# A change to a kernel

A Trainium2 kernel in raw Bass. Each change is traced through the code before it is run; then its result is given, and at the end why.

## The inputs

From the reference program:

~~~python
kernel_name = 'mk_gnn_ffn_d1_gnn_r8_2a9615'
~~~

The reference program's inputs, by name, type and shape:

~~~text
x: float32 [1250, 1024]
src: int32 [20000]
dst: int32 [20000]
edge_type_8: int32 [20000]
L0_gnn_weight: float32 [8, 1024, 1024]
L0_gnn_root: float32 [1024, 1024]
L0_gnn_bias: float32 [1024]
L0_gnn_w_gate: float32 [2048, 1024]
L0_gnn_b_gate: float32 [1024]
L0_ffn_weight: float32 [1024, 1024]
L0_ffn_gamma: float32 [1024]
L0_ffn_beta: float32 [1024]
~~~

## The kernel

This version passes the check below. Parts that the changes do not touch are left out, as marked.

~~~python
import contextlib
from contextlib import ExitStack
import concourse.bass as bass
from concourse import mybir
F32, F32R = mybir.dt.float32, mybir.dt.float32r
F16, BF16, I32 = mybir.dt.float16, mybir.dt.bfloat16, mybir.dt.int32
ALU = mybir.AluOpType
ACT = mybir.ActivationFunctionType
AX = mybir.AxisListType
P = 128
N, D, R, E = 1250, 1024, 8, 20000
TP = 125
NT = N // TP
KT = D // P
H = 512
NH = D // H
EC = E // TP
PAIRS = (E + NT * (2 * P - 1)) // (2 * P)
CH = 2 * PAIRS
AHEAD = 4
GS = 2 * AHEAD
CHX = CH + GS
STG = 4
NB = 5
LN_EPS = 1e-5
MAGIC = 1.5 * 2.0 ** 23
assert PAIRS % AHEAD == 0 and EC % NB == 0
def build(nc, x, src, dst, etype, wall, bias, bgate, wffn, gamma, beta, out):
    ctx = ExitStack()
    with ctx:
        def sb(name, shape, dt):
            return ctx.enter_context(nc.sbuf_tensor(name, shape, dt))
        def sem(name):
            return ctx.enter_context(nc.semaphore(name))
        y_dram = [nc.dram_tensor(f"y_dram{j}", [R * N, H], F32, kind="Internal").ap() for j in range(NH)]
        rz_dram = nc.dram_tensor("rz_dram", [2 * NH * N, H], F32, kind="Internal").ap()
        agg_dram = nc.dram_tensor("agg_dram", [N, H], F32, kind="Internal").ap()
        inv_dram = nc.dram_tensor("inv_dram", [P * NT * R, 1], F32, kind="Internal").ap()
        tern_dram = nc.dram_tensor("tern_dram", [KT * P, D], BF16, kind="Internal").ap()
        y2_dram = nc.dram_tensor("y2_dram", [N, D], F32, kind="Internal").ap()
        xn_dram = nc.dram_tensor("xn_dram", [N, D], F32, kind="Internal").ap()
        xt_hi = sb("xt_hi", [P, KT, N], F32R)
        xt_lo = sb("xt_lo", [P, KT, N], F32R)
        w_hi = sb("w_hi", [P, 2, KT, H], F32R)
        w_lo = sb("w_lo", [P, 2, KT, H], F32R)
        w_stage = sb("w_stage", [P, STG, H], F32)
# ... lines 47 to 65 left out
        def bank(name):
            return ctx.enter_context(nc.psum_tensor(name, [P, H], F32))
# ... lines 68 to 74 left out
        MB = len(mb)
        big = agg[:, :, :].rearrange("p t c -> p (t c)")
        gbig = gath[:, :, :].rearrange("p s c -> p (s c)")
        T = [big[:, i * D:(i + 1) * D] for i in range(5)]
        G = [gbig[:, i * D:(i + 1) * D] for i in range(3)]
        EV = evict[:, :, :].rearrange("p s c -> p (s c)")
        X0, X1 = extra[:, 0:D], extra[:, D:2 * D]
        gslot = [gath[:, i, :] for i in range(6)] + [extra[:, i * H:(i + 1) * H] for i in range(2)]
        U_left = [extra[:, i * H:(i + 1) * H] for i in (2, 3, 0, 1)]
# ... lines 84 to 86 left out
        xl_ready = sem("xl_ready")
        tr_ready = sem("tr_ready")
        tr_hi = sem("tr_hi")
        tr_lo = sem("tr_lo")
# ... lines 91 to 93 left out
        oh_tile = sem("oh_tile")
        rank_ready = sem("rank_ready")
        rank_used = sem("rank_used")
        s_wf = [sem("s_wf0"), sem("s_wf1")]
        wf_used = sem("wf_used")
        tern_ready = sem("tern_ready")
        tern_t = sem("tern_t")
        tern_c = sem("tern_c")
        tern_st = [sem("tern_st0"), sem("tern_st1")]
        part_in = sem("part_in")
        part_out = sem("part_out")
        w_landed = [sem(f"w_landed{i}") for i in range(STG)]
        w_first = [sem(f"w_first{k}") for k in range(KT)]
        w_hi_done = sem("w_hi_done")
        w_lo_done = sem("w_lo_done")
        y_ready = sem("y_ready")
        y_free = sem("y_free")
        y_stored = [sem("y_stored0"), sem("y_stored1")]
        oh_ready = sem("oh_ready")
        oh_used = sem("oh_used")
        eq_ready = sem("eq_ready")
        idx_ready = sem("idx_ready")
        s_inv = sem("s_inv")
        scratch_free = sem("scratch_free")
        agg_set = sem("agg_set")
        agg_out = sem("agg_out")
        icopy = sem("icopy")
        icopy_seen = sem("icopy_seen")
        g_landed = [sem(f"g_landed{i}") for i in range(GS)]
        gw_landed = [sem(f"gw_landed{i}") for i in range(GS)]
        msg_hi_done = sem("msg_hi_done")
        msg_lo_done = sem("msg_lo_done")
        agg_mm = sem("agg_mm")
        agg_added = sem("agg_added")
        root_added = sem("root_added")
        ul_in = sem("ul_in")
# ... lines 130 to 134 left out
        a_in = [sem("a_in0"), sem("a_in1")]
        x_in = [sem("x_in0"), sem("x_in1")]
        z_in = [sem("z_in0"), sem("z_in1")]
        y2_out = [sem("y2_out0"), sem("y2_out1")]
        xn_out = [sem("xn_out0"), sem("xn_out1")]
        s_nm = sem("s_nm")
        th_done = sem("th_done")
        xl2_ready = sem("xl2_ready")
        base_step = sem('base_step')
        base_ready = sem("base_ready")
        s_bc = sem("s_bc")
        gate_ready = [sem("gate_ready0"), sem("gate_ready1")]
        gate_taken = sem("gate_taken")
        y2_ready = sem("y2_ready")
# ... lines 149 to 165 left out
        C16 = NT * EC
        cumT, cumI = big[:, 0:C16], big[:, C16:2 * C16]
        rankV = big[0:TP, 2 * C16:3 * C16]
        g16 = gbig[0:TP, :].bitcast(BF16)
        oh_t, low_tri, ones_b = g16[:, 0:C16], g16[:, C16:C16 + 128], g16[:, C16 + 128:C16 + 256]
        G2b = T[2]
        tern_out = [T[3].bitcast(BF16)[:, q * D:(q + 1) * D] for q in range(2)]
        big16 = big[0:TP, :].bitcast(F16)
        w_all = idx_all[:, 1, :].bitcast(F32)
        OHW = NB * (P + 2 * CH + CH + TP + 3 + NT * R)
        def batch_slot(s):
            at, res = s * OHW, []
            for w in (P, 2 * CH, CH, TP + 3, NT * R):
                res.append(big16[:, at:at + NB * w].rearrange("p (c w) -> p c w", c=NB))
                at += NB * w
            return res
        batches = [batch_slot(0), batch_slot(1)]
        tern_v = [gbig.bitcast(BF16)[:, i * D:(i + 1) * D] for i in range(6)] + \
                 [T[4].bitcast(BF16)[:, i * D:(i + 1) * D] for i in range(2)]
        tern_w = [q.bitcast(BF16).rearrange("p (o k c) -> p o k c", o=KT // 2, k=KT) for q in (big[:, D:3 * D], gbig[:, 0:2 * D])]
        WS = w_stage[:, :, :].rearrange("p s c -> p (s c)")
        A = [G[0], G[1]]
        Xx = [G[2], T[0]]
        Rr = [T[1], T[2]]
        Zz = [T[3], T[4]]
        Xn = [WS[:, 0:D], WS[:, D:2 * D]]
        Xe = [Xn[0], Xn[1], Xx[0]]
        Ze = [Zz[0], Zz[1], Xx[1]]
        E_ORDER = [NT - 2, NT - 1] + list(range(NT - 2))
        exb, evb = extra[:, :].bitcast(BF16), EV.bitcast(BF16)
        Qb = [exb[:, 0:D], exb[:, D:2 * D], exb[:, 2 * D:3 * D]]
        qT = [q[:, 0:KT * TP].rearrange("p (k n) -> p k n", k=KT) for q in (exb[:, 3 * D:4 * D], evb[:, 0:D])]
        XA = T + G + [X0, X1]
        TRANSPOSE_AT = {(0, 1): 1, (1, 5): 2, (2, 3): 3, (3, 3): 4, (4, 5): 5, (5, 1): 6, (5, 5): 7, (6, 1): 8, (6, 5): 9}
        LN_GROUPS = ((0, 2), (2, 5), (5, NT))
        first_stage = [w_stage[:, 2, :], w_stage[:, 3, :], evict[:, 0, :], evict[:, 1, :]] + [w_stage[:, k, :] for k in range(STG)]
        cntt, capt, base, delta_t, cap_i, tmp10 = (sm[:, 10 * i:10 * i + 10] for i in range(6))
        one_rstd = capt
        smc = lambda i: sm[:, 60 + i:61 + i]
        nmean = amax
# ... lines 206 to 211 left out
        outscale, gms = smc(2), smc(3)
        rows = lambda ap, t: ap[t * TP:(t + 1) * TP, :]
        rz_v = rz_dram.rearrange("(u n) c -> n u c", u=2 * NH)
        f = lambda ap: ap.bitcast(F32)
        pairs_b1 = [0] + [2 if m % 4 == 3 and m < 32 else 1 for m in range(1, 4 * NT - 3)] + [0] * 3
        pairs_c1 = [0] * 2 + [3, 2] * (NT - 1)
        pairs_c2 = [3, 2] * (NT - 2) + [3] + [0] * 3
        assert 2 * sum(pairs_b1) == PAIRS and sum(pairs_c1) + sum(pairs_c2) == PAIRS
        LOOPS = (
            (0, 1, 2, None, None),
# ... lines 222 to 225 left out
        ROOT_R = 17
        def stored(u):
            return (u - 1 if isinstance(u, int) and u > ROOT_R else u) * NT
        def loop(eng, iters):
            return eng.Fori(0, iters) if iters > 1 else contextlib.nullcontext(0)
        def sorts(n, s, m):
            return n == 2 and s * NT + m < EC // NB // 2
        block = ctx.enter_context(nc.Block())
        def with_pairs(n, s, m):
            pairs = LOOPS[n][3]
            if pairs is None:
                return []
            at = sum(pairs[:s * NT + m])
            return range(at, at + pairs[s * NT + m])
        def with_chunks(n, s, m):
            pairs = with_pairs(n, s, m)
            if not pairs:
                return []
            first, last = 2 * pairs[0], 2 * (pairs[-1] + 1)
            if LOOPS[n][4] == 1:
                if len(pairs) == 2:
                    first -= 1
                elif last < 2 * sum(LOOPS[n][3]):
                    last -= 1
            return range(first, last)
        def places(count):
            return PLACES.get(count, [KT - 1 - (count - 1 - q) * 6 // count for q in range(count)])
        PLACES = {5: (2, 3, 5, 6, 7)}
        def before(n):
            return sum(lp[1] * sum(lp[3]) for lp in LOOPS[:n] if lp[3] and lp[4] == LOOPS[n][4])
        def lo_half(dve, n0, t):
            for h in range(2):
                dve.wait_ge(tr_hi, n0 + h + 1)
                dst3 = (xt_lo[:, 4 * h:4 * h + 4, t * TP:(t + 1) * TP])
                hi3 = f(xt_hi[:, 4 * h:4 * h + 4, t * TP:(t + 1) * TP])
                dve.tensor_tensor(dst3, tb[h][:, 0:4 * TP].rearrange("p (k n) -> p k n", k=4), hi3,
                                  ALU.subtract).then_inc(tr_lo, 1)
        @block.sync
        def _(sp):
            def load_w(g, k):
                sp.dma_start(w_stage[:, k % STG, :], wall[g * P:(g + 1) * P, :]).then_inc(w_landed[k % STG], 16)
            def load_x(t):
                sp.dma_start(XA[t][0:TP, :], rows(x, t)).then_inc(s_x[t], 16)
            def load_first(k):
                if k >= 6:
                    sp.wait_ge(w_lo_done, k - 5)
                sp.dma_start(first_stage[k], wall[k * P:(k + 1) * P, :]).then_inc(w_first[k], 16)
            for t in range(2):
# ... lines 274 to 283 left out
            for n, (first, iters, units, _, half) in enumerate(LOOPS):
                table, t0 = ((y_dram[0], 0), (y_dram[1], 8), (rz_dram, 16))[0 if first < 8 else 1 if first < 16 else 2]
                with loop(sp, iters) as i:
                    for s in range(units):
                        u = i * units + (first + s)
                        for m in range(NT):
                            if m < KT:
                                sp.wait_ge(w_lo_done, u * KT + (KT + m - STG + 1))
                                sp.dma_start(w_stage[:, m % STG, :], wall[bass.ds(u * (KT * P) + (KT + m) * P, P), :]
                                             ).then_inc(w_landed[m % STG], 16)
                            if n == 0 and s == 0 and m == 7:
                                sp.wait_ge(tr_lo, 2 * NT)
                                for a, t in ((src, ei[0]), (dst, ei[1]), (etype, ex[11].bitcast(I32))):
# ... lines 297 to 301 left out
                            if (n, s, m) == (5, 0, 4):
                                sp.wait_ge(u_summed, 16)
                                for t in range(2):
                                    sp.dma_start(U_left[t][0:TP, :], rz_dram[t * TP:(t + 1) * TP, :]).then_inc(ul_in, 16)
                            if (n, s) == (5, 1) and m >= 6:
                                sp.wait_ge(w_lo_done, 21 * KT + m - 6 - STG + 1)
                                load_w(21 * KT + m - 6, m - 6)
                            if (n, s, m) == (5, 1, 8):
                                sp.wait_ge(agg_added, 2 * PAIRS + MB)
                                for t in (2, 3):
                                    sp.dma_start(U_left[t][0:TP, :], rz_dram[t * TP:(t + 1) * TP, :]).then_inc(ul2_in, 16)
                                sp.dma_start(rz_dram[N:2 * N, :].rearrange("(t p) c -> p t c", p=TP), agg[0:TP, :, :]
                                             ).then_inc(ur_out, 16)
                            if n == 1 and s == 1 and m < KT:
                                sp.wait_ge(tern_c, m + 1)
                                sp.dma_start(tern_dram[m * P:(m + 1) * P, :], tern_out[m % 2]
                                             ).then_inc(tern_st[m % 2], 16)
            for k in range(STG, KT):
                sp.wait_ge(w_lo_done, 21 * KT + k - STG + 1)
                load_w(21 * KT + k, k)
            def load_u(t):
                sp.dma_start(A[t % 2][0:TP, :].rearrange("p (u c) -> p u c", u=2), rz_v[t * TP:(t + 1) * TP, 0:2, :]
                             ).then_inc(a_in[t % 2], 16)
            sp.wait_ge(ur_out, 16)
            for t in range(NT + 2):
                s = t % 2
                if t < NT:
                    if t >= 2:
                        sp.wait_ge(base_ready, t - 1)
                        load_u(t)
                        sp.wait_ge(y2_ready, 2 * (t - 1))
                    elif t == 1:
                        sp.wait_ge(th_done, 2)
                        sp.wait_ge(tr_ready, 2 * NT + 4)
                    sp.dma_start(Xx[s][0:TP, :], rows(x, t)).then_inc(x_in[s], 16)
                if 2 <= t < NT:
                    sp.wait_ge(y2_ready, 2 * (t - 1))
                    sp.dma_start(rows(y2_dram, t - 2), Zz[s][0:TP, :]).then_inc(y2_out[s], 16)
                    sp.wait_ge(y2_out[s], 16 * (t // 2))
                    sp.wait_ge(n_ready, t - 1)
                if t < NT:
                    sp.dma_start(Zz[s][0:TP, :].rearrange("p (u c) -> p u c", u=2), rz_v[t * TP:(t + 1) * TP, 2:4, :]
                                 ).then_inc(z_in[s], 16)
                if 2 <= t < NT:
                    sp.wait_ge(xn_ready, t - 1)
                    sp.dma_start(rows(xn_dram, t - 2), Xn[s][0:TP, :]).then_inc(xn_out[s], 16)
            def load_y(v):
                if v >= 3:
                    sp.wait_ge(o_out[v % 3], 16 * (v // 3))
                sp.dma_start(Ze[v % 3][0:TP, :], rows(y2_dram, E_ORDER[v])).then_inc(ze_in[v % 3], 16)
            ternary = tern_dram.rearrange("(o p) c -> p o c", p=P)
            sp.wait_ge(base_ready, NT)
            sp.wait_ge(xl2_ready, NT)
            sp.dma_start(tern_w[1].rearrange("p o k c -> p o (k c)"), ternary[:, 4:8, :]).then_inc(s_tern, 16)
            sp.wait_ge(y2_ready, 2 * NT)
            for q in range(2):
                sp.wait_ge(y2_out[q], 16 * (NT // 2 - 1))
                sp.wait_ge(xn_out[q], 16 * (NT // 2 - 1))
            sp.dma_start(Xe[2][0:TP, :], rows(xn_dram, E_ORDER[2])).then_inc(xe_in[2], 16)
            sp.dma_start(tern_w[0].rearrange("p o k c -> p o (k c)"), ternary[:, 0:4, :]).then_inc(s_tern, 16)
            load_y(2)
            for v in range(NT):
                sp.wait_ge(f_done, 2 * (v + 1))
                sp.dma_start(rows(out, E_ORDER[v]), Ze[v % 3][0:TP, :]).then_inc(o_out[v % 3], 16)
                if v + 3 < NT:
                    load_y(v + 3)
# ... lines 368 to 370 left out
        def _(pe):
            def transpose_tile(src_tile, n0):
                for h in range(2):
                    if n0 + h >= 2:
                        pe.wait_ge(tr_lo, n0 + h - 1)
                    for q in range(4):
                        ins = pe.transpose(tb[h][:, q * TP:(q + 1) * TP],
                                           src_tile[0:TP, (4 * h + q) * P:(4 * h + q + 1) * P], ident[0:TP, 0:TP])
                    ins.then_inc(tr_ready, 1)
            def transpose_u(t):
                for h, part in enumerate((U_left[t][0:TP, :], agg[0:TP, t, :])):
                    pe.wait_ge(tr_lo, 2 * NT + 2 * t + h - 1)
                    for q in range(4):
                        ins = pe.transpose(tb[h][:, q * TP:(q + 1) * TP], part[:, q * P:(q + 1) * P], ident[0:TP, 0:TP])
                    ins.then_inc(tr_ready, 1)
            def ranks():
                w2 = 2 * EC
                pe.wait_ge(s_const, 7)
                pe.wait_ge(oh_tile, 1)
                for q in range(NT // 2):
                    for n, tri, m in ((2 * q, ones_b, P), (2 * q + 1, low_tri, TP)):
                        if n >= 2:
                            pe.wait_ge(rank_used, n - 1)
                        pe.matmul(ab[n % 2][0:m, 0:w2], tri[:, 0:m], oh_t[:, q * w2:(q + 1) * w2], start=True, stop=True
                                  ).then_inc(rank_ready, 1)
            def chunk(c, e, pair, b):
                pe.wait_ge(msg_lo_done, c + 1)
                if e == 0:
                    pe.wait_ge(agg_added, pair + 1)
                pe.matmul(mb[b][0:TP, :], onehot[:, e, 0:TP], msg_hi[:, e, :], start=e == 0, stop=False)
                pe.matmul(mb[b][0:TP, :], onehot[:, e, 0:TP], msg_lo[:, e, :], start=False, stop=e == 1
                          ).then_inc(agg_mm, 1)
            def sort_batch(b, s):
                ohl, rhs, _, ohlow, oh80 = batches[s]
                pe.wait_ge(oh_ready, b + 1)
                for c in range(NB):
                    end = c == NB - 1
                    pe.matmul(perm_b[:, 0:2 * CH], ohl[:, c, :], rhs[:, c, :], start=False, stop=end, skip_group_check=True)
                    ins = pe.matmul(cnt_b[0:TP, 0:NT * R], ohlow[:, c, 0:TP], oh80[:, c, :], start=False, stop=end,
                                    skip_group_check=True)
                ins.then_inc(oh_used, 1)
            def products(bank_j, s, k, m):
                xh, xl = xt_hi[:, k, m * TP:(m + 1) * TP], xt_lo[:, k, m * TP:(m + 1) * TP]
                o = bank_j[0:TP, :]
                pe.matmul(o, xh, w_hi[:, s, k, :], start=k == 0, stop=False)
                pe.matmul(o, xh, w_lo[:, s, k, :], start=False, stop=False)
                return pe.matmul(o, xl, w_hi[:, s, k, :], start=False, stop=k == KT - 1)
            pe.wait_ge(s_const, 5)
            for n, (first, iters, units, pairs, half) in enumerate(LOOPS):
                with loop(pe, iters) as i:
                    for s in range(units):
                        for m in range(NT):
# ... lines 423 to 440 left out
                            for k in range(KT):
                                if m == 0:
                                    pe.wait_ge(w_lo_done, u * KT + (k + 1))
                                ins = products(yb[m % 2], s % 2, k, m)
                                if k == KT - 1:
                                    ins.then_inc(y_ready, 1)
                                for c in gaps.get(k, []):
                                    chunk(*c)
                                if n == 0 and s == 0 and (m, k) in TRANSPOSE_AT:
                                    t = TRANSPOSE_AT[m, k]
                                    pe.wait_ge(xl_ready, t + 1)
                                    transpose_tile(XA[t], 2 * t)
                            if n == 0 and (s, m) == (1, 3):
                                ranks()
                            if n == 1 and s == 1 and m < KT:
                                pe.wait_ge(tern_ready, m + 1)
                                if m >= 2:
# ... lines 458 to 461 left out
                                ins.then_inc(tern_t, 1)
                            if n == 1 and (s, m) == (1, NT - 1):
                                z = idx_all[:, :, :].rearrange("p a c -> p (a c)").bitcast(F16)
                                pe.matmul(perm_b[:, 0:2 * CH], z[:, 0:P], z[:, 0:2 * CH], start=True, stop=True)
                                pe.matmul(cnt_b[0:TP, 0:NT * R], z[:, 0:TP], z[:, 0:NT * R], start=True, stop=True)
                            if sorts(n, s, m):
                                sort_batch(i * (EC // NB // 2) + (s * NT + m), m % 2)
                            if (n, s) == (5, 1) and m in (7, 8):
                                pe.wait_ge(ul_in, 32)
                                pe.wait_ge(agg_added, 2 * PAIRS + MB)
                                transpose_u(m - 7)
            def gate(t, j):
                pe.wait_ge(tr_lo, 2 * NT + 2 * (t + 1))
                if t >= 2:
                    pe.wait_ge(gate_taken, 2 * (t - 2) + j + 1)
                for k in range(KT):
                    if t == 0:
                        pe.wait_ge(w_lo_done, (20 + j) * KT + k + 1)
                    ins = products(gb[t % 2][j], j, k, t)
                ins.then_inc(gate_ready[j], 1)
            def transpose_a(t):
                pe.wait_ge(a_in[t % 2], 16 * (t // 2))
                transpose_tile(A[t % 2], 2 * NT + 2 * t)
            pe.wait_ge(y_free, stored(20) + 2)
            pe.wait_ge(ul2_in, 32)
            for t in (2, 3):
                transpose_u(t)
            for t, j in ((0, 0), (1, 0), (0, 1), (1, 1)):
                gate(t, j)
            for t in range(2, NT):
                gate(t, 0)
                if 2 < t < NT - 1:
                    transpose_a(t + 1)
                gate(t, 1)
            def transpose_q(t):
                pe.wait_ge(q_ready, t + 1)
                if t >= 2:
                    pe.wait_ge(qt_done, t - 1)
                else:
                    pe.wait_ge(tr_lo, 4 * NT)
                tbb = tb[t % 2][:, :].bitcast(BF16)
                for k in range(KT):
                    ins = pe.transpose(tbb[:, k * P:k * P + TP], Qb[t % 3][0:TP, k * P:(k + 1) * P], ident_b[0:TP, 0:TP])
                ins.then_inc(qt_ready, 1)
# ... lines 506 to 521 left out
        def _(act):
            def tr_half(n, t, h):
                act.wait_ge(tr_ready, n + 1)
                act.activation(xt_hi[:, 4 * h:4 * h + 4, t * TP:(t + 1) * TP],
                               tb[h][:, 0:4 * TP].rearrange("p (k n) -> p k n", k=4), ACT.Copy).then_inc(tr_hi, 1)
            def w_split_hi(landed, s, k):
                act.wait_ge(w_landed[k % STG], landed)
                act.activation(w_hi[:, s, k, :], w_stage[:, k % STG, :], ACT.Copy).then_inc(w_hi_done, 1)
            def first_hi(k):
                act.wait_ge(w_first[k], 16)
                act.activation(w_hi[:, 0, k, :], first_stage[k], ACT.Copy).then_inc(w_hi_done, 1)
            def sqrt_group(g):
                t0, t1 = LN_GROUPS[g]
                act.wait_ge(sd_ready, g + 1)
                act.activation(mv[0:TP, t0:t1, 1], mv[0:TP, t0:t1, 1], ACT.Sqrt).then_inc(sd_done, 1)
# ... lines 537 to 546 left out
            for n, (first, iters, units, pairs, half) in enumerate(LOOPS):
                with loop(act, iters) as i:
                    for s in range(units):
                        u = i * units + (first + s)
                        for m in range(NT):
# ... lines 552 to 559 left out
                            def next_weights():
                                if 1 <= m <= KT:
                                    k = m - 1
                                    if k == 0 and first + s > 0:
                                        act.wait_ge(y_ready, u * NT)
                                    w_split_hi(u * 32 + 16 * (k // STG + 1), (s + 1) % 2, k)
# ... lines 566 to 582 left out
                            if (n, s) != (4, 1):
                                act.wait_ge(y_ready, u * NT + (m + 1))
                                if n == 0 and s == 0 and m == 0:
                                    act.wait_ge(w_lo_done, 4)
                                if n > 0 or s > 0 or m > 1:
                                    act.wait_ge(y_stored[m % 2], stored(u) * 8 + 16 * (m // 2))
                                act.activation(evict[0:TP, m % 2, :], yb[m % 2][0:TP, :], ACT.Copy).then_inc(y_free, 1)
                            if (n, s) == (5, 1) and m in (7, 8):
                                for h in range(2):
                                    tr_half(2 * NT + 2 * (m - 7) + h, m - 7, h)
                            if n == 1 and s == 1 and m < KT:
                                act.wait_ge(tern_t, m + 1)
                                if m >= 2:
                                    act.wait_ge(tern_st[m % 2], 16 * (m // 2))
                                act.activation(tern_out[m % 2], tb[m % 2][:, :].bitcast(BF16), ACT.Copy
                                               ).then_inc(tern_c, 1)
            def tanh(t):
                s = t % 2
                if t >= 2:
                    act.wait_ge(y2_ready, 2 * (t - 1))
                    act.wait_ge(a_in[s], 16 * (t // 2))
                    act.activation(Rr[s][0:TP, :], A[s][0:TP, :], ACT.Tanh).then_inc(th_done, 1)
                else:
                    act.wait_ge(ur_out, 16)
                    act.wait_ge(tr_ready, 2 * NT + 8)
                    for h, part in enumerate((U_left[t][0:TP, :], agg[0:TP, t, :])):
                        ins = act.activation(Rr[s][0:TP, h * H:(h + 1) * H], part, ACT.Tanh)
                    ins.then_inc(th_done, 1)
                act.wait_ge(th_done, t + 1)
                act.wait_ge(x_in[s], 16 * (t // 2 + 1))
                act.wait_ge(s_nm, 1)
                act.activation(A[s][0:TP, :], Xx[s][0:TP, :], ACT.Identity, bias=nmean[0:TP, t:t + 1],
                               scale=mv[0:TP, t, 1:2])
                act.activation(Xx[s][0:TP, :], Xx[s][0:TP, :], ACT.Identity, bias=nmean[0:TP, t:t + 1],
                               scale=one_rstd[0:TP, t:t + 1]).then_inc(xl2_ready, 1)
            act.wait_ge(y_ready, 20 * NT)
            for t in (2, 3):
                for h in range(2):
                    tr_half(2 * NT + 2 * t + h, t, h)
                for k in range(2 * (t - 2), 2 * (t - 1)):
                    w_split_hi(16 * (20 * 2 + k // STG + 1), 1, k)
            for k in range(4, KT):
                w_split_hi(16 * (20 * 2 + k // STG + 1), 1, k)
            for t in range(2):
                tanh(t)
            for t in range(NT):
                act.wait_ge(sd_ready, len(LN_GROUPS) + t + 1)
                act.activation(sm[0:TP, 0:1], sm[0:TP, 0:1], ACT.Sqrt).then_inc(sd_done, 1)
                if t + 2 < NT:
                    if t >= 2:
                        for h in range(2):
                            tr_half(2 * NT + 2 * (t + 2) + h, t + 2, h)
                    tanh(t + 2)
            for t in range(NT):
                act.wait_ge(qt_ready, t + 1)
                if t >= 2:
                    act.wait_ge(f_ready, 2 * (t - 1))
                act.activation(qT[t % 2], tb[t % 2][:, :].bitcast(BF16).rearrange("p (k n) -> p k n", k=KT)[:, :, 0:TP],
                               ACT.Copy).then_inc(qt_done, 1)
                if t + 3 < NT:
                    act.wait_ge(q_ready, t + 1)
                    act.dma_start(Xe[t % 3][0:TP, :], rows(xn_dram, E_ORDER[t + 3])).then_inc(xe_in[t % 3], 16)
        @block.vector
        def _(dve):
            steps = [0]
            def done(ins):
                steps[0] += 1
                ins.then_inc(s_dve, 1)
                dve.wait_ge(s_dve, steps[0])
            dve.sem_inc(agg_added, MB)
            def row_stats(tile, mean_var, wait=True):
                for h in range(2):
                    done(dve.bn_stats(stats[0:TP, h, :], tile[:, h * H:(h + 1) * H]))
                done(dve.bn_aggr(mean_var, stats[0:TP, 0:2, :].rearrange("p a b -> p (a b)")))
            def normalise(t):
                dve.tensor_scalar(XA[t][0:TP, :], XA[t][0:TP, :], mv[0:TP, t, 0:1], mv[0:TP, t, 1:2], ALU.subtract, ALU.mult
                                  ).then_inc(xl_ready, 1)
            def statistics(t):
                dve.wait_ge(s_x[t], 16)
                row_stats(XA[t][0:TP, :], mv[0:TP, t, :])
            def roots(g):
                t0, t1 = LN_GROUPS[g]
                dve.tensor_scalar(mv[0:TP, t0:t1, 1], mv[0:TP, t0:t1, 1], LN_EPS, None, ALU.add).then_inc(sd_ready, 1)
                dve.wait_ge(sd_done, g + 1)
                done(dve.reciprocal(mv[0:TP, t0:t1, 1], mv[0:TP, t0:t1, 1]))
                for t in range(t0, t1):
                    normalise(t)
            def split_x(t):
                lo_half(dve, 2 * t, t)
# ... lines 672 to 703 left out
            for q in range(NT // 2):
                for n, dest, m in ((2 * q, cumT, P), (2 * q + 1, rankV, TP)):
                    dve.wait_ge(rank_ready, n + 1)
                    dve.tensor_copy(dest[:, q * w2:(q + 1) * w2], ab[n % 2][0:m, 0:w2]).then_inc(rank_used, 1)
            dve.wait_ge(rank_used, NT)
            done(dve.tensor_tensor(rankV, rankV, cumT[0:TP, :], ALU.subtract))
# ... lines 710 to 750 left out
            for o in range(KT):
                dve.wait_ge(s_wf[o % 2], 16 * (KT // 2 + o // 2 + 1))
                w = T[o % 2]
                done(dve.tensor_scalar(G2b, w, nthr, None, ALU.is_lt))
                dve.scalar_tensor_tensor(tern_v[o], w, thr, G2b, ALU.is_gt, ALU.subtract).then_inc(tern_ready, 1)
                dve.wait_ge(tern_ready, o + 1)
                done(dve.scalar_tensor_tensor(G2b, w, 1.0, tern_v[o], ALU.mult, ALU.mult, accum_out=asum[:, o:o + 1]))
# ... lines 758 to 764 left out
            dve.sem_inc(oh_used, 2)
            def bc(ap, w):
                return ap.unsqueeze(2).to_broadcast([TP, NB, w])
            def io(w):
                return iota[0:TP, 0:w].unsqueeze(1).to_broadcast([TP, NB, w])
# ... lines 770 to 802 left out
            def split(c, at, half):
                e, s6, n = at % 2, at % GS, c + half * CH
                factor = w_slot[:, s6, :] if half == 0 else w_all[:, bass.ds(c, 1)]
                dve.wait_ge(agg_mm, n + 1)
                dve.tensor_scalar(onehot[:, e, 0:TP], iota[:, 0:TP], low_s[:, bass.ds(c, 1)], None, ALU.is_equal)
                dve.wait_ge(msg_hi_done, n + 1)
                dve.scalar_tensor_tensor(msg_lo[:, e, :], gslot[s6], factor, f(msg_hi[:, e, :]),
                                         ALU.mult, ALU.subtract).then_inc(msg_lo_done, 1)
                if half == 0:
                    dve.tensor_copy(w_all[:, bass.ds(c, 1)], w_slot[:, s6, :]).then_inc(w_kept, 1)
            def add(p, at, half):
                v = dve.value_load(tile_i[0:1, bass.ds(p, 1)], min_val=0, max_val=NT - 1)
                dve.wait_ge(agg_mm, 2 * p + (2 * half * PAIRS + 4))
                dve.wait_ge(agg_added, p + (half * PAIRS + MB))
                acc = agg[0:TP, bass.ds(v, 1), :]
                dve.tensor_tensor(acc, acc, mb[at % MB][0:TP, :].unsqueeze(1), ALU.add).then_inc(agg_added, 1)
            def edges(first, last, half):
                def step(p, at):
                    for e in range(2):
                        split(2 * p + (2 + e), 2 * at + 2 + e, half)
                    add(p, at, half)
# ... lines 824 to 829 left out
                for p in range(first, last):
                    if p + 1 < PAIRS:
                        step(p, p)
                    else:
                        add(p, p, half)
            dve.wait_ge(idx_ready, 2)
            for half in range(NH):
# ... lines 837 to 839 left out
                if half == 0:
                    edges(0, PAIRS, 0)
                    continue
                at = sum(pairs_c1[:NT])
                edges(0, at, 1)
                for m in range(NT):
                    edges(at, at + pairs_c1[NT + m], 1)
                    at += pairs_c1[NT + m]
                    dve.wait_ge(y_ready, ROOT_R * NT + m + 1)
                    dve.wait_ge(agg_added, PAIRS + at + MB)
                    dve.tensor_tensor(agg[0:TP, m, :], yb[m % 2][0:TP, :], agg[0:TP, m, :], ALU.add).then_inc(root_added, 1)
                    dve.wait_ge(root_added, m + 1)
                edges(at, PAIRS, 1)
            done(dve.tensor_tensor(nmean[0:TP, :], mv[0:TP, :, 0], mv[0:TP, :, 1], ALU.mult))
            done(dve.tensor_scalar(one_rstd[0:TP, :], mv[0:TP, :, 1], 1.0, None, ALU.add))
            dve.tensor_scalar(nmean[0:TP, :], nmean[0:TP, :], -1.0, None, ALU.mult).then_inc(s_nm, 1)
            for t in range(4):
                lo_half(dve, 2 * NT + 2 * t, t)
            mvt = sm[0:TP, 2:4]
            for t in range(NT):
                s = t % 2
                r, z, xn = (b[s][0:TP, :] for b in (Rr, Zz, Xn))
                dve.wait_ge(base_ready, t + 1)
                for j in range(NH):
                    zj, rj = (b[:, j * H:(j + 1) * H] for b in (z, r))
                    dve.wait_ge(gate_ready[j], t + 1)
                    dve.tensor_tensor(rj, gb[t % 2][j][0:TP, :], rj, ALU.mult).then_inc(gate_taken, 1)
                    dve.wait_ge(gate_taken, 2 * t + j + 1)
                    dve.tensor_tensor(zj, zj, rj, ALU.add).then_inc(y2_ready, 1)
                    dve.wait_ge(y2_ready, 2 * t + j + 1)
                    done(dve.bn_stats(stats[0:TP, j, :], zj))
                done(dve.bn_aggr(mvt, stats[0:TP, 0:2, :].rearrange("p a b -> p (a b)")))
                done(dve.tensor_scalar(sm[0:TP, 1:2], mvt[:, 1:2], LN_EPS, LN_EPS, ALU.add, ALU.mult))
                dve.tensor_tensor(sm[0:TP, 0:1], sm[0:TP, 1:2], mvt[:, 1:2], ALU.add).then_inc(sd_ready, 1)
                if t >= 2:
                    dve.wait_ge(xn_out[s], 16 * (t // 2))
                else:
                    dve.wait_ge(s_bc, 32)
                dve.scalar_tensor_tensor(xn, z, mvt[:, 0:1], X0[0:TP, :], ALU.subtract, ALU.mult).then_inc(n_ready, 1)
                dve.wait_ge(sd_done, len(LN_GROUPS) + t + 1)
                done(dve.reciprocal(sm[0:TP, 0:1], sm[0:TP, 0:1]))
                dve.wait_ge(n_ready, t + 1)
                dve.scalar_tensor_tensor(xn, xn, sm[0:TP, 0:1], X1[0:TP, :], ALU.mult, ALU.add).then_inc(xn_ready, 1)
                dve.wait_ge(xn_ready, t + 1)
                dve.tensor_reduce(amax[0:TP, t:t + 1], xn, AX.X, ALU.max, apply_absolute_value=True).then_inc(xn_maxed, 1)
# ... lines 885 to 917 left out
        def _(pool):
# ... lines 919 to 928 left out
            pool.sem_inc(agg_mm, 2)
            def w_split_lo(done_hi, s, k):
                pool.wait_ge(w_hi_done, done_hi)
                pool.tensor_tensor(w_lo[:, s, k, :], w_stage[:, k % STG, :], f(w_hi[:, s, k, :]), ALU.subtract
                                   ).then_inc(w_lo_done, 1)
            for k in range(KT):
                pool.wait_ge(w_hi_done, k + 1)
                pool.tensor_tensor(w_lo[:, 0, k, :], first_stage[k], f(w_hi[:, 0, k, :]), ALU.subtract).then_inc(w_lo_done, 1)
            def triangles():
                pool.wait_ge(tr_lo, 2 * NT)
                pool.memset(ones_b, 1.0)
                pool.memset(low_tri, 1.0).then_inc(s_const, 1)
                pool.wait_ge(s_const, 6)
                pool.affine_select(out=low_tri, in_=low_tri, compare_op=ALU.is_gt, fill=0.0, base=0,
                                   pattern=[[1, 128]], channel_multiplier=-1).then_inc(s_const, 1)
            def load_ffn(o):
                if o >= 2:
                    pool.wait_ge(wf_used, o - 1)
                if o >= KT:
                    pool.wait_ge(scratch_free, 1)
                pool.dma_start(T[o % 2], wffn[(o % KT) * P:(o % KT + 1) * P, :]).then_inc(s_wf[o % 2], 16)
            def part_sum(n):
                pool.wait_ge(part_in, n + 1)
                pool.partition_all_reduce(psums[:, 0:2], both, P, bass.bass_isa.ReduceOp.add).then_inc(part_out, 1)
# ... lines 953 to 965 left out
            def set_agg(half):
                pool.dma_start(agg[0:TP, :, :], bias[half * H:(half + 1) * H].unsqueeze(0).unsqueeze(0).to_broadcast([TP, NT, H])
                               ).then_inc(agg_set, 16)
            for n, (first, iters, units, pairs, half) in enumerate(LOOPS):
                if n == 3:
                    pool.wait_ge(idx_ready, 1)
                    pool.dma_start(inv_dram.rearrange("(p c) o -> p (c o)", p=P), big[:, 2048:2048 + NT * R]).then_inc(s_inv, 16)
                    pool.wait_ge(s_inv, 16)
                    pool.wait_ge(idx_ready, 2)
                    set_agg(0)
                if n == 4:
                    pool.wait_ge(agg_added, PAIRS + MB)
                    pool.dma_start(agg_dram.rearrange("(t p) c -> p t c", p=TP), agg[0:TP, :, :]).then_inc(agg_out, 16)
                    pool.wait_ge(agg_out, 16)
# ... lines 980 to 989 left out
                with loop(pool, iters) as i:
                    for s in range(units):
                        u = i * units + (first + s)
                        for m in range(NT):
                            for p in with_pairs(n, s, m):
                                q = before(n) + p
                                if half == 1 and q + AHEAD >= PAIRS:
                                    continue
                                pool.wait_ge(msg_lo_done, i * (2 * sum(pairs)) + (2 * (q + 1) + half * CH))
# ... lines 999 to 1001 left out
                            if 1 <= m <= KT:
                                w_split_lo(u * KT + (KT + m), (s + 1) % 2, m - 1)
                            if (n, s, m) == (4, 1, 2):
                                for q in range(2):
                                    pool.wait_ge(y_stored[q], 16 * ROOT_R * NT // 2)
                                pool.dma_start(rz_dram[0:N, :], agg_dram, accum_op=ALU.add, max_dma_last_dim=4 * H
                                               ).then_inc(u_summed, 16)
                            if n == 0 and s == 0 and m == 7:
                                triangles()
                            if n == 0 and s == 0 and 6 <= m:
                                load_ffn(2 * m - 12)
                                load_ffn(2 * m - 11)
                            if n == 0 and (s, m) == (1, 2):
                                part_sum(0)
                            if n == 1 and s == 0 and m < KT:
                                load_ffn(KT + m)
                            if n == 1 and (s, m) == (1, NT - 1):
                                part_sum(1)
            for k in range(KT):
                w_split_lo(21 * KT + k + 1, 1, k)
            for q in range(2):
                pool.wait_ge(y_stored[q], 8 * stored(20))
            pool.dma_start(EV[0:TP, :], bgate.unsqueeze(0).to_broadcast([TP, D])).then_inc(s_bg, 16)
            pool.wait_ge(agg_added, 2 * PAIRS + MB)
            pool.wait_ge(th_done, 2)
            pool.wait_ge(tr_ready, 2 * NT + 8)
            for ap, dest in ((gamma, X0), (beta, X1)):
                pool.dma_start(dest[0:TP, :], ap.unsqueeze(0).to_broadcast([TP, D])).then_inc(s_bc, 16)
            for t in range(NT):
                s = t % 2
                a, xx, r, z = (b[s][0:TP, :] for b in (A, Xx, Rr, Zz))
                pool.wait_ge(xl2_ready, t + 1)
                pool.tensor_tensor(r, r, a, ALU.subtract)
                if t == 0:
                    pool.wait_ge(s_bg, 16)
                pool.wait_ge(z_in[s], 16 * (t // 2 + 1))
                pool.tensor_tensor(z, z, EV[0:TP, :], ALU.add).then_inc(base_step, 1)
                pool.wait_ge(base_step, 2 * t + 1)
                pool.tensor_tensor(z, z, r, ALU.mult).then_inc(base_step, 1)
                pool.wait_ge(base_step, 2 * t + 2)
                pool.tensor_tensor(z, z, xx, ALU.add).then_inc(base_ready, 1)
            pool.wait_ge(gm_in, 1)
            pool.partition_all_reduce(gms[0:TP, :], gmx[0:TP, :], TP, bass.bass_isa.ReduceOp.max).then_inc(gm_out, 1)
def kernel(**inputs):
    import numpy as np
    from concourse import bacc
    from concourse.bass_utils import run_bass_kernel_spmd
    a = {k: np.asarray(v) for k, v in inputs.items()}
    rel, root, wg = a["L0_gnn_weight"], a["L0_gnn_root"], a["L0_gnn_w_gate"]
    mats = [(rel[r], j) for j in range(NH) for r in range(R)]
    mats += [(m, j) for m in (root, wg[D:], wg[:D]) for j in range(NH)]
    wall = np.concatenate([m[:, j * H:(j + 1) * H] for m, j in mats], axis=0)
    arrays = {
        "x": a["x"], "src": a["src"], "dst": a["dst"], "edge_type": a["edge_type_8"], "weights": wall,
        "bias": a["L0_gnn_bias"], "b_gate": a["L0_gnn_b_gate"], "ffn_weight": a["L0_ffn_weight"],
        "ffn_gamma": a["L0_ffn_gamma"], "ffn_beta": a["L0_ffn_beta"],
    }
    arrays = {k: np.ascontiguousarray(v) for k, v in arrays.items()}
    nc = bacc.Bacc("TRN2", target_bir_lowering=False, num_devices=1)
    args = [nc.dram_tensor(f"in_{k}", v.shape, mybir.dt.from_np(v.dtype), kind="ExternalInput").ap()
            for k, v in arrays.items()]
    args.append(nc.dram_tensor("out_y", (N, D), F32, kind="ExternalOutput").ap())
    build(nc, *args)
    r = run_bass_kernel_spmd(nc, [{f"in_{k}": v for k, v in arrays.items()}], core_ids=[0])
    return r.results[0]["out_y"]
~~~

## The check

Each version is built for the chip and then run in the instruction-level simulator with its race detector on. The run must end, and the outputs must be finite and agree with the reference within bounds. A version can fail by a data race, a semaphore race, a deadlock, NaN or inf, wrong values, a read of memory that it has not written, or a refusal by the build. The simulator fills memory that was never written with NaN and refuses most reads of bytes that still belong to an earlier tile. The race detector takes semaphore waits and drains, with what follows from them, as order. Queue order serves between TensorE's matmuls and transposes, except in the row-tile case below; on another engine it does not order a compute instruction's write after an earlier compute instruction's read, whatever the distance. It also counts as data races, when nothing orders them, two engines on one PSUM bank and 32-partition quadrant, reads included; two matmuls from different row tiles of one tiling mode into one bank and quadrant; and two Pool instructions in which different Q7 cores both read or both write the same 16 partitions, the cores being counted from each operand's start partition. A wait on an engine's compute instruction covers its earlier compute instructions. Most reads of SBUF or PSUM bytes last written under another tensor's name are refused, padding included.

## Change 1, to the kernel above

~~~diff
--- before.py
+++ after.py
@@ -106,6 +106,7 @@
         w_first = [sem(f"w_first{k}") for k in range(KT)]
         w_hi_done = sem("w_hi_done")
         w_lo_done = sem("w_lo_done")
+        last_lo = sem("last_lo")
         y_ready = sem("y_ready")
         y_free = sem("y_free")
         y_stored = [sem("y_stored0"), sem("y_stored1")]
@@ -186,8 +187,8 @@
         WS = w_stage[:, :, :].rearrange("p s c -> p (s c)")
         A = [G[0], G[1]]
         Xx = [G[2], T[0]]
-        Rr = [T[1], T[2]]
-        Zz = [T[3], T[4]]
+        Rr = [T[3], T[4]]
+        Zz = [T[1], T[2]]
         Xn = [WS[:, 0:D], WS[:, D:2 * D]]
         Xe = [Xn[0], Xn[1], Xx[0]]
         Ze = [Zz[0], Zz[1], Xx[1]]
@@ -317,7 +318,7 @@
                                 sp.dma_start(tern_dram[m * P:(m + 1) * P, :], tern_out[m % 2]
                                              ).then_inc(tern_st[m % 2], 16)
             for k in range(STG, KT):
-                sp.wait_ge(w_lo_done, 21 * KT + k - STG + 1)
+                sp.wait_ge(last_lo, k - STG + 1)
                 load_w(21 * KT + k, k)
             def load_u(t):
                 sp.dma_start(A[t % 2][0:TP, :].rearrange("p (u c) -> p u c", u=2), rz_v[t * TP:(t + 1) * TP, 0:2, :]
@@ -475,8 +476,10 @@
                 if t >= 2:
                     pe.wait_ge(gate_taken, 2 * (t - 2) + j + 1)
                 for k in range(KT):
-                    if t == 0:
-                        pe.wait_ge(w_lo_done, (20 + j) * KT + k + 1)
+                    if t == 0 and j == 0:
+                        pe.wait_ge(w_lo_done, 20 * KT + k + 1)
+                    elif t == 0:
+                        pe.wait_ge(last_lo, k + 1)
                     ins = products(gb[t % 2][j], j, k, t)
                 ins.then_inc(gate_ready[j], 1)
             def transpose_a(t):
@@ -604,7 +607,6 @@
                     act.activation(Rr[s][0:TP, :], A[s][0:TP, :], ACT.Tanh).then_inc(th_done, 1)
                 else:
                     act.wait_ge(ur_out, 16)
-                    act.wait_ge(tr_ready, 2 * NT + 8)
                     for h, part in enumerate((U_left[t][0:TP, :], agg[0:TP, t, :])):
                         ins = act.activation(Rr[s][0:TP, h * H:(h + 1) * H], part, ACT.Tanh)
                     ins.then_inc(th_done, 1)
@@ -619,12 +621,10 @@
             for t in (2, 3):
                 for h in range(2):
                     tr_half(2 * NT + 2 * t + h, t, h)
-                for k in range(2 * (t - 2), 2 * (t - 1)):
-                    w_split_hi(16 * (20 * 2 + k // STG + 1), 1, k)
-            for k in range(4, KT):
+            tanh(0)
+            for k in range(KT):
                 w_split_hi(16 * (20 * 2 + k // STG + 1), 1, k)
-            for t in range(2):
-                tanh(t)
+            tanh(1)
             for t in range(NT):
                 act.wait_ge(sd_ready, len(LN_GROUPS) + t + 1)
                 act.activation(sm[0:TP, 0:1], sm[0:TP, 0:1], ACT.Sqrt).then_inc(sd_done, 1)
@@ -855,6 +855,9 @@
             dve.tensor_scalar(nmean[0:TP, :], nmean[0:TP, :], -1.0, None, ALU.mult).then_inc(s_nm, 1)
             for t in range(4):
                 lo_half(dve, 2 * NT + 2 * t, t)
+            for k in range(KT):
+                dve.wait_ge(w_hi_done, 21 * KT + k + 1)
+                dve.tensor_tensor(w_lo[:, 1, k, :], w_stage[:, k % STG, :], f(w_hi[:, 1, k, :]), ALU.subtract).then_inc(last_lo, 1)
             mvt = sm[0:TP, 2:4]
             for t in range(NT):
                 s = t % 2
@@ -1017,8 +1020,6 @@
                                 load_ffn(KT + m)
                             if n == 1 and (s, m) == (1, NT - 1):
                                 part_sum(1)
-            for k in range(KT):
-                w_split_lo(21 * KT + k + 1, 1, k)
             for q in range(2):
                 pool.wait_ge(y_stored[q], 8 * stored(20))
             pool.dma_start(EV[0:TP, :], bgate.unsqueeze(0).to_broadcast([TP, D])).then_inc(s_bg, 16)
~~~

### Trace

1. The hunks, in order.
- New semaphore `last_lo`.
- `Rr` and `Zz` trade places: `Rr` becomes T[3], T[4] and `Zz` becomes T[1], T[2] (views of `agg`).
- SP: `load_w` for k = 4..7 waits on `last_lo` instead of `w_lo_done`.
- PE `gate`: at t == 0, j == 1 it waits on `last_lo`.
- ACT `tanh`: the `tr_ready` wait is dropped in the t < 2 branch.
- ACT tail: `tanh(0)` now stands before all eight `w_split_hi`, and `tanh(1)` after them.
- DVE: eight subtractions into `w_lo[:, 1, k, :]`, each incrementing `last_lo`, placed after the `lo_half` loop.
- Pool: the tail loop of `w_split_lo` is removed.

2. `last_lo` and `w_lo_done` counts. Pool makes 8 increments at the start and 8 per unit; with units up to 19 the total is 8 + 160 = 168 = 21 * KT. The gate weights are units 20 and 21, which agrees. Remaining waits on `w_lo_done` are:
- SP in (5, 1), m = 6..9: 21 * 8 + (m - 6) - 3 gives 165..168, within reach.
- Gate j = 0: 20 * 8 + k + 1 gives 161..168, within reach.

The former 169..176 went with the removed Pool loop, and their printed waiters moved to `last_lo`, whose total is 8. SP asks for 1..4 and PE for 1..8. Only DVE increments it, so the counts agree.

3. The new DVE operands. `w_lo` is F32R in SBUF, `w_stage` is F32, and `f(w_hi)` is F32. All start at partition 0, so the two SBUF inputs share a quadrant. This is the same subtraction that Pool did, and VectorE can perform it. `w_hi_done` stands at 168 before the tail, so the wait for 21 * 8 + k + 1 = 169..176 matches ACT's eight tail splits. Earlier readers of `w_lo` slot 1 are unit 19's matmuls; ACT waits `y_ready, 20 * NT` before the tail, and DVE follows through `w_hi_done`. That access is ordered.

4. The swap of T. `big` is `agg` flattened: 10 tiles of 512 columns. T[0] holds tiles 0-1, T[1] tiles 2-3, T[2] tiles 4-5, T[3] tiles 6-7 and T[4] tiles 8-9. Does the first tanh now overwrite a live tile? `tanh(0)` writes Rr[0] = T[3], tiles 6-7. The store of all of `agg` to `rz_dram` increments `ur_out`, and ACT waits `ur_out, 16`. `transpose_u` reads only tiles 0..3. The dropped `tr_ready, 2 * NT + 8` wait had protected tiles 2-3, which tanh no longer writes. The removal is sound for Rr.

5. Does the load of Zz[0] now overwrite tiles 2-3 while PE transposes them? At t = 0 SP issues the z load into Zz[0] = T[1] with only `ur_out` directly ahead. PE's `transpose_u(2)` and `transpose_u(3)` read `agg[0:TP, 2, :]` and tile 3, ending at `tr_ready` 2 * NT + 8. The preceding SP loop waits `last_lo` 1..4. DVE reaches its first `last_lo` increment after `lo_half` for t = 3, which waits `tr_hi` 2 * NT + 8. ACT increments that after waiting `tr_ready` 2 * NT + 8. So the z load could be issued only after those transposes, and this suspicion closes through the new semaphore.

6. That chain makes SP depend on DVE, hence on ACT. Can ACT reach the split? ACT's tail order is now:
- `tr_half` for tiles 2 and 3;
- `tanh(0)`;
- `w_split_hi` for k = 0..7;
- `tanh(1)`.

Inside `tanh(0)` the waits in order are `ur_out, 16`, then `th_done, 1`, `x_in[0], 16 * (0 // 2 + 1)` = 16, and `s_nm, 1`. All precede the first tail `w_split_hi`.

7. Where is `x_in[0]` raised? The line is SP's `sp.dma_start(Xx[s][0:TP, :], rows(x, t)).then_inc(x_in[s], 16)` in the loop `for t in range(NT + 2)`. For t = 0 it comes after `for k in range(STG, KT)` and after `sp.wait_ge(ur_out, 16)`. The early loads of x use `s_x[t]`, a different semaphore. Each t adds 16 to its parity, and the wait for tile t is 16 * (t // 2 + 1), so the printed counts leave no room for an extra earlier increment.

8. The tail by hand, with `w_hi_done` = 168 and `last_lo` = 0.
- SP has issued stage loads k = 0..3 and the `agg` store, and arrives at k = 4: `sp.wait_ge(last_lo, 4 - 4 + 1)`, that is 1.
- DVE does `lo_half` for t = 0..3, then `dve.wait_ge(w_hi_done, 169)`.
- ACT finishes the `tr_half` calls, `ur_out` lands, both halves of the tanh run, and `th_done` becomes 1. ACT then stands at `act.wait_ge(x_in[0], 16)` with value 0.
- `w_hi_done` 169 comes only from ACT's `w_split_hi(..., 1, 0)`, after `tanh(0)`.
- `last_lo` 1 comes only from DVE after 169.
- `x_in[0]` 16 comes only from SP after `last_lo` reaches 4.

The cycle is ACT → SP (`x_in[0]`) → DVE (`last_lo`) → ACT (`w_hi_done`). Each engine waits in its own stream and cannot pass its wait. In the earlier order the splits preceded both tanh calls, so SP's k = 4..7 loads could drain before ACT needed x.

9. Could another increment break the cycle? Pool has no remaining tail split, and `last_lo` has a single printed producer. Being new, it cannot be touched by the left-out unchanged lines. `w_hi_done` at 169 would need an extra split, and the count of 168 is fixed by the passing code.

10. Remaining places. Pool issues the `EV` load after the `y_stored` waits, then halts at `th_done, 2`, because `tanh(1)` is never reached. PE can run gates (0, 0) and (1, 0), then halts in gate (0, 1) at `last_lo, 1`. These are consequences. The printed accesses before the stop are ordered: Rr[0] by `ur_out`, and U tiles 0 and 1 are only read. No space or operand refusal is seen.

11. Weighing: the swap and the DVE split close by their waits, but the place of `tanh(0)` ahead of `w_split_hi` closes a three-engine cycle that holds on every schedule. The forecast is a deadlock at `x_in[0]`, before any output tile is written.

Verdict before the run: it deadlocks (chance of passing: 3 in 100).

### Result

The version deadlocked.

~~~text
DeadlockException: Deadlock detected!
simulate(): machine quiescent with 48 timeline(s) still parked — deadlock:
  core 0 I-10185: parked on SemWait { wait: SyncWait { sync_type: semaphore, id: 190, ant_name: Some("x_in0"), wait_mode: sem_ge_imm, wait_value: Some(16), wait_reg: None }, receive_overhead_ns: 4 }
  core 0 I-13213: parked on SemWait { wait: SyncWait { sync_type: semaphore, id: 144, ant_name: Some("w_hi_done"), wait_mode: sem_ge_imm, wait_value: Some(169), wait_reg: None }, receive_overhead_ns: 7 }
  core 0 I-1524: parked on SemWait { wait: SyncWait { sync_type: semaphore, id: 146, ant_name: Some("last_lo"), wait_mode: sem_ge_imm, wait_value: Some(1), wait_reg: None }, receive_overhead_ns: 0 }
  core 0 I-16274: parked on SemWait { wait: SyncWait { sync_type: semaphore, id: 199, ant_name: Some("th_done"), wait_mode: sem_ge_imm, wait_value: Some(2), wait_reg: None }, receive_overhead_ns: 8 }
[cut]
~~~

## Trying a fix

Step 8 names this cycle: `x_in0` 16, `w_hi_done` 169, `last_lo` 1; the message is cut. SP must load x tile 0 before its `last_lo` waits, keeping `tanh(0)` early. The swap also left `tern_w[0]` on T[1], T[2], now the live Zz; it must follow Rr.

~~~diff
--- before.py
+++ after.py
@@ -184,5 +184,5 @@
         tern_v = [gbig.bitcast(BF16)[:, i * D:(i + 1) * D] for i in range(6)] + \
                  [T[4].bitcast(BF16)[:, i * D:(i + 1) * D] for i in range(2)]
-        tern_w = [q.bitcast(BF16).rearrange("p (o k c) -> p o k c", o=KT // 2, k=KT) for q in (big[:, D:3 * D], gbig[:, 0:2 * D])]
+        tern_w = [q.bitcast(BF16).rearrange("p (o k c) -> p o k c", o=KT // 2, k=KT) for q in (big[:, 3 * D:5 * D], gbig[:, 0:2 * D])]
         WS = w_stage[:, :, :].rearrange("p s c -> p (s c)")
         A = [G[0], G[1]]
@@ -318,4 +318,6 @@
                                 sp.dma_start(tern_dram[m * P:(m + 1) * P, :], tern_out[m % 2]
                                              ).then_inc(tern_st[m % 2], 16)
+            sp.wait_ge(ur_out, 16)
+            sp.dma_start(Xx[0][0:TP, :], rows(x, 0)).then_inc(x_in[0], 16)
             for k in range(STG, KT):
                 sp.wait_ge(last_lo, k - STG + 1)
@@ -335,5 +337,6 @@
                         sp.wait_ge(th_done, 2)
                         sp.wait_ge(tr_ready, 2 * NT + 4)
-                    sp.dma_start(Xx[s][0:TP, :], rows(x, t)).then_inc(x_in[s], 16)
+                    if t > 0:
+                        sp.dma_start(Xx[s][0:TP, :], rows(x, t)).then_inc(x_in[s], 16)
                 if 2 <= t < NT:
                     sp.wait_ge(y2_ready, 2 * (t - 1))
~~~

`ur_out` needs no tail split, so x tile 0 lands, ACT leaves `tanh(0)` and the splits feed `last_lo`. Xx[0] is free by then, since the store behind `ur_out` follows `agg_added`; each `x_in` total is unchanged. T[3] and T[4] are free after `y2_ready` reaches 2 * NT, while Zz keeps the last two y tiles. The remaining risk is a left-out line that uses the old places of Rr or Zz, or an order once supplied by a moved wait. Chance of passing: 83 in 100.

The patched version passed the check.

The run confirms that the ring is gone: the patch cures it and keeps the early `tanh(0)`, the swap and the DVE split (the patched version was not run on a chip). The added `ur_out` wait holds SP's weight loads k = 4..7 behind nothing new: in change 1 they already wait for `last_lo`, whose first increment follows `tanh(0)` and so its wait for `ur_out`. SP's later `sp.wait_ge(ur_out, 16)` is left redundant. The `tern_w` edit was not tested alone, so the pass does not prove that it was needed.

## Why change 1 failed

A wait may not depend on work that its own engine issues behind it. Before the change, ACT's tail splits preceded both `tanh` calls and Pool made the low halves, so the stage loads did not need `tanh`.

A chip would hang too: the Trainium skill's page on debugging hangs names an unsatisfiable set of semaphore waits as a cause.

The trace in hindsight. The forecast was right, and step 8 decided it.

Step 2's "Remaining waits on `w_lo_done` are" lists two, but SP's `load_first` and the main loops of SP, PE and ACT wait on it too, at reachable values. Its 20 units rest on partly left-out `LOOPS`. Step 4 says that the dropped `tr_ready` wait had protected tiles 2-3. ACT's `tr_half` calls for t = 2, 3, which come first, already wait up to 2 * NT + 8, so that wait was redundant, and its removal is sound.

Step 11's "the swap and the DVE split close by their waits" is false for the swap. `tern_w[0]` was still `big[:, D:3 * D]`, now `Zz`; it would be loaded while `Ze[0]` and `Ze[1]` hold the last two tiles, y2 not yet stored to `out`. The patched version moves it to `big[:, 3 * D:5 * D]`. No run showed this fault: the deadlock came before it, and the patch mended both together.

To carry over. When a change moves an instruction ahead of others on one engine, follow each wait inside it to its producer's stream, and check that the producer is not held by the work just moved behind. When buffer names are swapped, check every other view of the same bytes.
